# A change to a kernel

A Trainium2 kernel in Tile. Each change is traced through the code before it is run; then its result is given, and at the end why.

## The inputs

The reference program's inputs, by name, type and shape:

~~~text
L0_attn_X: float32 [4, 512, 512]
L0_attn_ln_w: float32 [512]
L0_attn_ln_b: float32 [512]
L0_attn_W_in: float32 [512, 1536]
L0_attn_W_out: float32 [512, 512]
L0_ffn_gate_w: float32 [512, 64]
L0_ffn_bias: float32 [64]
L0_ffn_w_gate: float32 [64, 512, 192]
L0_ffn_w_up: float32 [64, 512, 192]
L0_ffn_w_down: float32 [64, 192, 512]
L0_ffn_ws_gate: float32 [512, 192]
L0_ffn_ws_up: float32 [512, 192]
L0_ffn_ws_down: float32 [192, 512]
~~~

## The kernel

This version passes the check below. Parts that the changes do not touch are left out, as marked.

~~~python
import math
from contextlib import ExitStack
import concourse.bass as bass
import concourse.tile as tile
from concourse import mybir
from concourse.masks import make_identity
from concourse._compat import with_exitstack
F32 = mybir.dt.float32
BF = mybir.dt.bfloat16
U32 = mybir.dt.uint32
I32 = mybir.dt.int32
AF = mybir.ActivationFunctionType
ALU = mybir.AluOpType
AX = mybir.AxisListType
P = 128
B, S, D = 4, 512, 512
T = B * S
NT = T // P
TPB = S // P
DC = D // P
H, DH = 16, 32
HG = P // DH
NC = H // HG
ROT = DH // 2
E, K, F = 64, 6, 192
G, KG = 8, 4
EG = E // G
# ... lines 28 to 30 left out
EPS = 1e-5
SA, SB = 12, 8
XW = D + E
WS, WX = 2, 3
FC = F - P
GA = 6
# ... lines 37 to 43 stand in the diff
        if self.left:
            self.left.pop(0)[1]()
    def short(self):
        if self.left and self.left[0][0] < 1.0:
            self.take()
    def long(self, keep=0):
# ... lines 50 to 58 stand in the diff
    nc = tc.nc
    X = X.flatten_outer_dims()
    out = out.flatten_outer_dims()
    const = ctx.enter_context(tc.tile_pool(name="const", bufs=1))
    small = ctx.enter_context(tc.tile_pool(name="small", bufs=4))
    xp = ctx.enter_context(tc.tile_pool(name="xp", bufs=3))
    wp = ctx.enter_context(tc.tile_pool(name="wp", bufs=WS))
    dram = ctx.enter_context(tc.tile_pool(name="dram", bufs=1, space=bass.MemoryType.DRAM))
    gw = const.tile([P, DC, E], F32, name="gw")
    nc.scalar.dma_start(gw, gate_w.rearrange("(p c) e -> p c e", c=DC))
    bias_h = const.tile([P, E], F32, name="bias_h")
    nc.scalar.dma_start(bias_h, bias.partition_broadcast(P))
    nc.gpsimd.tensor_scalar(bias_h, bias_h, 0.5, None, ALU.add)
    wsgu = const.tile([P, 2, DC, F], F32, name="wsgu")
    wsd = const.tile([FH, 2, D], F32, name="wsd")
    lnw_b = const.tile([P, D], F32, name="lnw_b")
    lnb_b = const.tile([P, D], F32, name="lnb_b")
# ... lines 76 to 80 left out
    before = const.tile([P, P], BF, name="before")
    nc.gpsimd.affine_select(out=before, in_=ones, compare_op=ALU.is_gt, fill=0.0, base=0,
                            pattern=[[1, P]], channel_multiplier=-1)
    ones8 = const.tile([P, G, G], F32, name="ones8")
    nc.gpsimd.memset(ones8, 1.0)
    lower = const.tile([P, G, G], F32, name="lower")
    nc.gpsimd.affine_select(out=lower, in_=ones8, compare_op=ALU.is_gt, fill=0.0, base=0,
                            pattern=[[1, G], [-1, G]], channel_multiplier=0)
    digit_a = const.tile([P, SA, EG], BF, name="digit_a")
    nc.gpsimd.iota(digit_a, pattern=[[1, SA], [0, EG]], base=1, channel_multiplier=0,
                   allow_small_or_imprecise_dtypes=True)
    digit_b = const.tile([P, SB, EG], BF, name="digit_b")
    nc.gpsimd.iota(digit_b, pattern=[[1, SB], [0, EG]], base=0, channel_multiplier=0,
                   allow_small_or_imprecise_dtypes=True)
    part_1 = const.tile([P, 1], F32, name="part_1")
    nc.gpsimd.iota(part_1, pattern=[[0, 1]], base=1, channel_multiplier=1, allow_small_or_imprecise_dtypes=True)
    dump = const.tile([P, 1], F32, name="dump")
    nc.gpsimd.iota(dump, pattern=[[0, 1]], base=T + 1, channel_multiplier=1, allow_small_or_imprecise_dtypes=True)
    same = const.tile([CAP, EG], BF, name="same")
    sel = const.tile([CAP, SB, SA, SB], BF, name="sel")
    with tc.tile_pool(name="once", bufs=1) as once:
        eyes = once.tile([CAP, EG, SA], BF, name="eyes")
        nc.gpsimd.affine_select(out=eyes, in_=ones[:CAP, :EG * SA].rearrange("p (e a) -> p e a", e=EG),
                                compare_op=ALU.is_equal, fill=0.0, base=0,
                                pattern=[[-1, EG], [-EG, SA]], channel_multiplier=1)
        nc.vector.tensor_reduce(same, eyes, AX.X, ALU.max)
        band = once.tile([CAP, SA], BF, name="band")
        nc.vector.tensor_reduce(band, eyes.rearrange("p e a -> p a e"), AX.X, ALU.max)
        nc.gpsimd.memset(sel, 0.0)
        for b in range(SB):
# ... lines 111 to 141 stand in the diff
            nc.tensor.matmul(gu[:rows, :2 * F].rearrange("p (w f) -> p w f", w=2),
                             lhsT=bT[:, c, :], rhs=weights[:, :, c, :], start=c == 0, stop=c == DC - 1)
        sg = pool.tile([P, F], F32, tag="sg", name="sg")
        h = pool.tile([P, F], F32, tag="h", name="h")
        nc.scalar.activation(sg[:rows], gu[:rows, 0:F], AF.Tanh, scale=0.5)
        nc.vector.scalar_tensor_tensor(sg[:rows], sg[:rows], 1.0, gu[:rows, 0:F], ALU.add, ALU.mult)
        nc.vector.tensor_mul(h[:rows], sg[:rows], gu[:rows, F:2 * F])
        return h
    xn_d = [dram.tile([T + P, XW], F32, tag=f"xn_d{i}", name=f"xn_d{i}") for i in range(2)]
    total = [[dram.tile([T + P, D], F32, tag=f"total{i}{j}", name=f"total{i}{j}") if (i, j) != (1, 0) else out
              for j in range(2)] for i in range(2)]
    late_d = dram.tile([S, D], F32, tag="late_d", name="late_d")
    def clear(layer, tiles):
        done = [nc.sync.dma_start(total[layer][1][t * P:(t + 1) * P, :], zero[:, :D]).ins for t in tiles]
# ... lines 156 to 162 left out
    SENT = mybir.DependencyInfo(mybir.DependencyClass.Sync, mybir.DependencyReason.DATA)
# ... lines 164 to 174 left out
    def load_now(*args):
        for go in load_pair(*args):
            go()
    class Route:
        def __init__(self, layer):
            self.layer = layer
            self.before_g = const.tile([P, E], BF, tag=f"before{layer}", name="before_g")
            nc.vector.memset(self.before_g, 0.0)
            self.acc = const.tile([CAP, G, 2 * SB, EG], BF, tag="acc", name="acc")
            self.en = const.tile([CAP, E], U32, tag="en", name="en")
            self.stats, self.xn, self.xT, self.lgs, self.h, self.hT = {}, {}, {}, {}, {}, {}
            self.M, self.Ms, self.late = {}, {}, []
        def use(self, rp, psT, psM, xn_bufs, xt_bufs, span):
# ... lines 188 to 195 stand in the diff
            if g not in self.lgs:
                self.lgs[g] = self.rp.tile([P, TPB, E], F32, tag="lgs", name="lgs")
        def row(self, g, xs, i):
            t = g * TPB + i
            xn = self.rp.tile([P, D], F32, tag="xn", name="xn", bufs=self.xn_bufs)
            rs, off = self.stats.pop((g, i))
            nc.scalar.activation(xn.rearrange("p (c q) -> p q c", c=DC), xs[i].rearrange("p (q c) -> p q c", c=DC),
                                 AF.Identity, scale=rs, bias=off)
            nc.sync.dma_start(xn_d[self.layer][t * P:(t + 1) * P, 0:D], xn)
            self.xn[g, i] = xn
        def turn(self, g, i):
            xT = self.xp.tile([P, DC, P], F32, tag="xT", name="xT", bufs=self.xt_bufs)
            transposed(xT, self.xn.pop((g, i)), DC, P, P, self.psT, nc.scalar.copy)
            self.xT[g, i] = xT
        def score(self, g, i):
            lg = self.psM.tile([P, 512], F32, tag="ps", name="lg")
            for c in range(DC):
                nc.tensor.matmul(lg[:, :E], lhsT=self.xT[g, i][:, c, :], rhs=gw[:, c, :],
# ... lines 214 to 219 stand in the diff
                                           ALU.mult, ALU.add)
            gs = sb.rearrange("p t (g e) -> p (t g) e", g=G)
            m1 = rp.tile([P, TPB * G, 4], F32, tag="m1", name="m1", bufs=1)
            m2 = rp.tile([P, TPB * G, 4], F32, tag="m2", name="m2", bufs=1)
            mt = rp.tile([P, TPB * G, 2], F32, tag="mt", name="mt", bufs=1)
            nc.vector.tensor_tensor(m1, gs[:, :, 0:4], gs[:, :, 4:8], ALU.max)
            nc.vector.tensor_tensor(m2, gs[:, :, 0:4], gs[:, :, 4:8], ALU.min)
            for w in (2, 1):
                nc.vector.tensor_tensor(mt[:, :, 0:w], m1[:, :, 0:w], m1[:, :, w:2 * w], ALU.min)
# ... lines 229 to 234 stand in the diff
            own = grp.unsqueeze(3).to_broadcast([P, TPB, G, G])
            gt = rp.tile([P, TPB, G, G], F32, tag="gt", name="gt", bufs=1)
            eq = rp.tile([P, TPB, G, G], F32, tag="eq", name="eq", bufs=1)
            nc.vector.tensor_tensor(gt, other, own, ALU.is_gt)
            nc.vector.tensor_tensor(eq, other, own, ALU.is_equal)
            eqv = eq.rearrange("p t g j -> p t (g j)")
# ... lines 241 to 246 stand in the diff
            inn = rp.tile([P, TPB * G], F32, tag="inn", name="inn")
            off = rp.tile([P, TPB * G], F32, tag="off", name="off")
# ... lines 249 to 254 stand in the diff
            nc.vector.tensor_tensor(sx[:, :, :E].rearrange("p t (g e) -> p t g e", g=G),
# ... lines 256 to 261 stand in the diff
            nc.vector.memset(top[:, :, K:], BIG)
# ... lines 263 to 268 stand in the diff
            nc.vector.tensor_copy(Ms[:, 0, :], self.before_g)
            for i in range(1, TPB):
                nc.vector.tensor_add(Ms[:, i, :], Ms[:, i - 1, :], M[:, i - 1, :])
# ... lines 272 to 277 stand in the diff
            nc.vector.tensor_reduce(den, wt, AX.X, ALU.add)
            nc.vector.reciprocal(den, den)
            nc.vector.tensor_scalar(den, den, W_SCALE, None, ALU.mult)
            nc.vector.tensor_tensor(wt, wt, den.unsqueeze(2).to_broadcast([P, TPB, E]), ALU.mult)
            self.late.append((xn_d[self.layer][g * S:(g + 1) * S, D:XW].rearrange("(t p) e -> p t e", p=P), wt))
        def count(self, g):
            rp, M, Ms = self.rp, self.M.pop(g), self.Ms.pop(g)
            pp = self.psM.tile([P, 512], F32, tag="ps", name="pp")
            n = TPB * E
            nc.tensor.matmul(pp[:, :n], lhsT=before, rhs=M.rearrange("p t e -> p (t e)"), start=True, stop=False)
            nc.tensor.matmul(pp[:, :n], lhsT=ones, rhs=Ms.rearrange("p t e -> p (t e)"), start=False, stop=True)
            ppv = pp[:, :n].rearrange("p (t e) -> p t e", t=TPB)
            q = rp.tile([P, TPB, E], I32, tag="eq", name="q", bufs=1)
            nc.vector.tensor_copy(q, ppv)
            nc.vector.tensor_single_scalar(q, q, SB.bit_length() - 1, ALU.arith_shift_right)
            lo = rp.tile([P, TPB, E], BF, tag="lo", name="lo", bufs=1)
            nc.vector.scalar_tensor_tensor(lo, q, -float(SB), ppv, ALU.mult, ALU.add)
            nc.vector.scalar_tensor_tensor(M, ppv, float(CAP), M, ALU.is_lt, ALU.mult)
            hv = rp.tile([P, TPB, E], BF, tag="hv", name="hv", bufs=1)
            nc.vector.scalar_tensor_tensor(hv, q, 1.0, M, ALU.add, ALU.mult)
            self.hv, self.lo = hv, lo
        def digits(self, g, i):
            rp, n = self.rp, self.span
            hi, lo = [t[:, i:i + n, :].rearrange("p t (g e) -> p (t g) e", g=G) for t in (self.hv, self.lo)]
# ... lines 302 to 319 stand in the diff
                for q in range(h):
                    for j in range(n):
                        r = j * G + k * h + q
                        nc.tensor.matmul(ov[:, q].rearrange("p w e -> p (w e)"),
                                         lhsT=A[:, r].rearrange("p a e -> p (a e)"),
                                         rhs=V[:, r].rearrange("p w b -> p (w b)"), start=j == 0, stop=j == n - 1)
                to = self.acc[:, k * h:(k + 1) * h]
                if g + i == 0:
                    nc.vector.tensor_copy(to, ov)
                else:
                    nc.vector.tensor_tensor(to, ov, to, ALU.add)
        def finish(self):
            Z = self.rp.tile([CAP, 2, SB, G, EG], BF, tag="Z", name="Z", bufs=1)
# ... lines 333 to 351 left out
        def down(self, g, xs, i, to=None):
# ... lines 353 to 363 left out
    def experts(layer, en, extra, psA, psB, psD):
        with ExitStack() as s:
            ep = s.enter_context(tc.tile_pool(name=f"ep{layer}", bufs=2))
            rows = {}
# ... lines 368 to 374 left out
            def turn(e):
                bTs[e] = ep.tile([P, DC, CAP], F32, tag="bT", name="bT", bufs=4)
                transposed(bTs[e], rows[e], DC, P, CAP, psA, nc.vector.tensor_copy)
            def hidden(n):
                wg, wu, _ = loaded[layer, n]
# ... lines 380 to 420 left out
            turn(0)
            turn(1)
            for n in range(E // 2 + 1):
                for e in range(2 * n + GA, min(2 * n + GA + 2, E)):
                    load_rows(e)
                if n + 1 < E // 2:
                    turn(2 * n + 2)
                    turn(2 * n + 3)
                if n < E // 2:
                    hidden(n)
                if n > 0:
                    down(n - 1)
# ... lines 433 to 444 stand in the diff
            xs = []
            for t in range(NT):
                g, i = divmod(t, TPB)
                x = (rp if g == 0 else xp).tile([P, D], F32, tag=f"x{i}", name=f"x{i}", bufs=1 if g == 0 else 3)
                nc.sync.dma_start(x, X[t * P:(t + 1) * P, :])
                if i == 0:
                    xs.append([])
                xs[g].append(x)
                if t == TPB - 1:
                    nc.sync.dma_start(wsgu[:, 0], ws_gate.rearrange("(p c) f -> p c f", c=DC))
# ... lines 455 to 461 stand in the diff
                    route.row(0, xs[0], i)
                    route.turn(0, i)
                if i > 0:
                    route.score(0, i - 1)
            rest = [go for n in range(WS + WX) for go in load_pair(0, n, extra)]
            more = [lambda t=t: clear(0, (t,)) for t in range(NT + 1)]
            more += [lambda: nc.sync.dma_start(rope_sb, rope.rearrange("(i p) c -> p i c", p=P)),
                     lambda: nc.sync.dma_start(lnw_b, ln_w.partition_broadcast(P)),
                     lambda: nc.sync.dma_start(lnb_b, ln_b.partition_broadcast(P))]
            def some(n):
                for todo in (rest, more):
                    for _ in range(min(n, len(todo))):
                        todo.pop(0)()
            for g in range(B):
# ... lines 476 to 482 left out
                for i in range(TPB + 1):
                    if i > 0 and g < B - 1:
                        route.turn_h(g, i - 1)
                    if i < TPB and g < B - 1:
                        route.turn(g + 1, i)
                        route.gate(g, i)
                        route.score(g + 1, i)
                        if i + 1 < TPB:
                            route.row(g + 1, xs[g + 1], i + 1)
                    route.store()
                    some(1)
                    if i == TPB - 1:
                        route.count(g)
                    if i > 0 and g < B - 1:
# ... lines 497 to 509 stand in the diff
                if i > 0:
                    route.turn_h(B - 1, i - 1)
                    route.down(B - 1, xs[B - 1], i - 1, late_d[(i - 1) * P:i * P, :])
            route.store()
    win = []
    for n in range(4):
        if n % 2 == 0:
            slot = wp.tile([P, 4608], F32, tag="w", name="w")
        win.append(slot[:, n % 2 * DC * D:(n % 2 + 1) * DC * D].rearrange("p (c f) -> p c f", c=DC))
        src = W_out if n == 3 else W_in[:, n * D:(n + 1) * D]
        nc.sync.dma_start(win[n], src.rearrange("(c p) f -> p c f", p=P))
    with ExitStack() as s:
        qp = s.enter_context(tc.tile_pool(name="qp", bufs=2))
        ap = s.enter_context(tc.tile_pool(name="ap", bufs=2))
# ... lines 524 to 530 stand in the diff
        nc.gpsimd.memset(pick1, 1.0)
        pick = qp.tile([P, NC, P], F32, name="pick", bufs=1)
        nc.gpsimd.memset(pick, 0.0)
        for j in range(HG):
            nc.gpsimd.affine_select(out=pick[j * DH:j * DH + DH], in_=pick1[j * DH:j * DH + DH],
                                    compare_op=ALU.is_equal, fill=0.0, base=0,
                                    pattern=[[-1, NC], [0, P]], channel_multiplier=1)
# ... lines 538 to 584 stand in the diff
                    nc.tensor.matmul(pq, lhsT=lTs[i][:, c, :], rhs=win[n][:, c, :],
                                     start=c == 0, stop=c == DC - 1)
                if n == 2:
                    nc.scalar.copy(v[b][:, i, :], pq)
                    return
                qk = ap.tile([P, H, DH], F32, tag="qk", name="qk")
# ... lines 591 to 596 stand in the diff
                    nc.vector.tensor_tensor(
                        rt[:, :, o:ROT:2], qk[:, :, 1 - o:ROT:2],
                        sinb[:, o:ROT:2].unsqueeze(1).to_broadcast([P, H, ROT // 2]), ALU.mult)
                nc.vector.tensor_tensor(qk[:, :, 0:ROT], qk[:, :, 0:ROT], cosb, ALU.mult)
                nc.vector.tensor_add(qk[:, :, 0:ROT], qk[:, :, 0:ROT], rt)
            def heads(i, n):
                to = (qT, kT)[n][b][:, :, i * P:(i + 1) * P]
                if n == 0:
# ... lines 605 to 615 stand in the diff
                if i + 1 < TPB:
                    pieces.append((0.5, lambda i=i: turn(i + 1)))
                pieces.append((3.4, lambda i=i: proj(i, 2)))
# ... lines 619 to 651 stand in the diff
                    pieces.append((0.3, lambda i=i: route.turn_h(b, i - 1)))
                pieces.append((4.3, lambda i=i: gated(i)))
                if i + 1 < TPB:
# ... lines 655 to 678 stand in the diff
            for c in range(NC):
                for q in range(TPB):
                    scs = [psS.tile([P, 2, S], F32, tag="sc", name="sc") for _ in range(2)]
                    for j in range(HG):
                        rows = slice(j * DH, (j + 1) * DH)
                        nc.tensor.matmul(scs[j // 2][:, j % 2, :], lhsT=qT[b][rows, c, q * P:(q + 1) * P],
                                         rhs=kT[b][rows, c, :], start=True, stop=True)
# ... lines 686 to 691 stand in the diff
                                             bias=nmq[:, q, j * DH + c:j * DH + c + 1],
                                             accum_out=sm[:, q, j, c:c + 1])
                    pieces.long(keep)
            nc.scalar.activation(sm, sm, AF.Ln)
            nc.vector.tensor_tensor(nmv[:, :, :, 0:NC], nmv[:, :, :, 0:NC], sm, ALU.subtract)
        def rows_of_sums(b):
            nmT[b] = qp.tile([P, S], F32, tag="nmT", name="nmT", bufs=1)
            ps = psT.tile([P, 512], F32, tag="ps", name="ps_m")
            for q in range(TPB):
                nc.tensor.transpose(ps[:, q * P:(q + 1) * P], nmq[:, q, :], ident)
            nc.scalar.copy(nmT[b], ps)
        def context(b, pieces, room):
            cx = {}
            def scores(c, kt):
                scs = [psS.tile([P, 2, S], F32, tag="sc", name="sct") for _ in range(2)]
                for j in range(HG):
                    rows = slice(j * DH, (j + 1) * DH)
                    nc.tensor.matmul(scs[j // 2][:, j % 2, :], lhsT=kT[b][rows, c, kt * P:(kt + 1) * P],
                                     rhs=qT[b][rows, c, :], start=True, stop=False)
                for j in range(HG):
                    rows = slice(j * DH, j * DH + NC)
# ... lines 713 to 720 left out
            def values(c, kt, pTs):
# ... lines 722 to 727 left out
                for j in range(HG):
                    h = c * HG + j
                    nc.tensor.matmul(cx[c][j * DH:(j + 1) * DH, :], lhsT=v[b][:, kt, h * DH:(h + 1) * DH],
                                     rhs=pTs[j // 2][:, j % 2, :], start=kt == 0, stop=kt == TPB - 1)
                if kt == TPB - 1:
                    nc.vector.tensor_copy(qT[b][:, c, :], cx.pop(c))
            held = None
            for c in range(NC):
                for kt in range(TPB):
                    scs = scores(c, kt)
                    pieces.short()
                    pTs = exps(scs)
# ... lines 740 to 789 stand in the diff
                work.take()
                work.take()
            if b + 2 == B:
# ... lines 793 to 803 stand in the diff
            p[1]()
        load_now(1, 1, None)
    with ExitStack() as s:
        extra = s.enter_context(tc.tile_pool(name="wx1", bufs=WX))
        for n in range(WS, WS + WX):
            load_now(1, n, extra)
        psA = s.enter_context(tc.tile_pool(name="psA1", bufs=2, space=bass.MemoryType.PSUM))
        psB = s.enter_context(tc.tile_pool(name="psB1", bufs=2, space=bass.MemoryType.PSUM))
        psD = s.enter_context(tc.tile_pool(name="psD1", bufs=4, space=bass.MemoryType.PSUM))
        with ExitStack() as f:
            g = B - 1
            route.use(f.enter_context(tc.tile_pool(name="rp2", bufs=1)), psA, psD, TPB, TPB, TPB)
            for tiles in ((0, 1), (2, 3)):
                route.begin(g, xs[g], tiles)
                for i in tiles:
                    route.row(g, xs[g], i)
            for i in range(TPB + 1):
                if i < TPB:
                    route.turn(g, i)
                if i > 0:
                    route.score(g, i - 1)
            route.choose(g)
            for i in range(TPB):
                route.gate(g, i)
                route.turn_h(g, i)
                if i > 0:
# ... lines 830 to 835 stand in the diff
            route.store()
        experts(1, route.en, extra, psA, psB, psD)
        for t in range(NT):
            rows = slice(t * P, (t + 1) * P)
            nc.gpsimd.dma_start(out[rows, :], total[1][1][rows, :], accum_op=ALU.add, max_dma_last_dim=D)
# ... lines 841 to 843 left out
def _rope_table():
    import numpy as np
    f = np.float32
    inv = f(1.0) / np.power(f(10000.0), np.arange(0, ROT, 2, dtype=f) / f(ROT)).astype(f)
    ang = np.arange(S, dtype=f)[:, None] * inv[None, :]
# ... lines 849 to 851 left out
def kernel(**inputs):
# ... lines 853 to 861 left out
    for name, a in given.items():
        arrays[f"in_{name}_dram"] = a
        args.append(nc.dram_tensor(f"in_{name}_dram", a.shape, _mybir.dt.from_np(a.dtype), kind="ExternalInput").ap())
    args.append(nc.dram_tensor("out_0_dram", (B, S, D), _mybir.dt.float32, kind="ExternalOutput").ap())
# ... lines 866 to 869 left out
~~~

## The check

Each version is built for the chip and then run in the instruction-level simulator with its race detector on. The run must end, and the outputs must be finite and agree with the reference within bounds. A version can fail by a data race, a semaphore race, a deadlock, NaN or inf, wrong values, a read of memory that it has not written, or a refusal by the build. The simulator fills memory that was never written with NaN and refuses most reads of bytes that still belong to an earlier tile. Tile gives a tile its slot at its first write; tiles of one tag take their slots in the order in which the code first writes them, while other ready work may be reordered; a deadlock over slots is found when the kernel is built. The race detector takes semaphore waits and drains, with what follows from them, as order. Queue order serves between TensorE's matmuls and transposes, except in the row-tile case below; on another engine it does not order a compute instruction's write after an earlier compute instruction's read, whatever the distance. It also counts as data races, when nothing orders them, two engines on one PSUM bank and 32-partition quadrant, reads included; two matmuls from different row tiles of one tiling mode into one bank and quadrant; and two Pool instructions in which different Q7 cores both read or both write the same 16 partitions, the cores being counted from each operand's start partition. A wait on an engine's compute instruction covers its earlier compute instructions. Most reads of SBUF or PSUM bytes last written under another tensor's name are refused, padding included.

## Change 1, to the kernel above

~~~diff
--- before.py
+++ after.py
@@ -37,7 +37,7 @@
 W_SCALE = 0.25 * 2.5
 class Pieces:
     def __init__(self):
-        self.left = []
+        self.left, self.deferred, self.later = [], [], []
     def add(self, pieces):
         self.left.extend(pieces)
     def take(self):
@@ -50,9 +50,16 @@
         if sum(p[0] >= 1.0 for p in self.left) > keep:
             self.short()
             self.take()
+    def flush(self, n=0):
+        todo, self.deferred = self.deferred + self.later[:n], []
+        del self.later[:n]
+        for go in todo:
+            go()
     def all(self):
         while self.left:
             self.take()
+            self.flush()
+        self.flush(len(self.later))
 @with_exitstack
 def macaron_kernel(ctx: ExitStack, tc: tile.TileContext, X, ln_w, ln_b, W_in, W_out, gate_w, bias,
                    w_gate, w_up, w_down, ws_gate, ws_up, ws_down, rope, out):
@@ -111,31 +118,38 @@
             nc.gpsimd.tensor_copy(sel[:, b, :, b], band)
     zero = const.tile([P, XW], F32, name="zero")
     nc.gpsimd.memset(zero, 0.0)
-    def norm_stats(rows, own=""):
-        n = len(rows)
-        def stat(name, *dims, dtype=F32):
-            return small.tile([P, n, *dims], dtype, tag=name + own, name=name)
-        st, mv, v, c, rs = stat("st", 6), stat("mv", 2), stat("v"), stat("c"), stat("rs")
-        half = stat("half", dtype=I32)
+    def row_stats(rows, own=""):
+        mv = small.tile([P, len(rows), 2], F32, tag="mv" + own, name="mv")
         for i, r in enumerate(rows):
-            nc.vector.bn_stats(st[:, i, :], r)
-            nc.vector.bn_aggr(mv[:, i, :], st[:, i, :])
-        nc.vector.tensor_scalar(v, mv[:, :, 1], EPS, None, ALU.add)
+            st = small.tile([P, 6], F32, tag="st", name="st")
+            nc.vector.bn_stats(st, r)
+            nc.vector.bn_aggr(mv[:, i, :], st)
+        return mv
+    def rsqrt(v, n):
+        c, rs = (small.tile([P, n], F32, tag=f"{t}{n}", name=t) for t in ("c", "rs"))
+        half = small.tile([P, n], I32, tag=f"half{n}", name="half")
         nc.vector.tensor_single_scalar(half, v.bitcast(I32), 1, ALU.arith_shift_right)
         nc.vector.tensor_scalar(rs.bitcast(I32), half, -1.0, float(0x5f3759df), ALU.mult, ALU.add)
         for _ in range(3):
             nc.vector.scalar_tensor_tensor(c, rs, -0.5, rs, ALU.mult, ALU.mult)
             nc.vector.tensor_mul(c, c, v)
             nc.vector.scalar_tensor_tensor(rs, c, 1.5, rs, ALU.add, ALU.mult)
-        return mv, rs
-    def normalize(dst, src, mv, rs, i):
-        nc.vector.tensor_scalar(dst, src, mv[:, i, 0:1], rs[:, i:i + 1], ALU.subtract, ALU.mult)
+        return rs
+    def norm_stats(mv, n):
+        v = small.tile([P, n], F32, tag=f"v{n}", name="v")
+        nc.vector.tensor_scalar(v, mv[:, :, 1], EPS, None, ALU.add)
+        return rsqrt(v, n)
+    def both_stats(mv, n):
+        v = small.tile([P, 2, n], F32, tag=f"vv{n}", name="vv")
+        nc.vector.tensor_scalar(v[:, 0], mv[:, :, 1], EPS, None, ALU.add)
+        nc.vector.tensor_scalar(v[:, 1], mv[:, :, 1], 1.0 + EPS, EPS * EPS, ALU.mult, ALU.add)
+        return rsqrt(v.rearrange("p w n -> p (w n)"), 2 * n)
     def transposed(dst, src, n, w, rows, pool, copy):
         ps = pool.tile([P, 512], F32, tag="ps", name="ps_t")
         view = ps[:w, :n * rows].rearrange("p (c r) -> p c r", c=n)
         for c in range(n):
             nc.tensor.transpose(view[:, c, :], src[:, c * w:(c + 1) * w], ident[:rows, :rows])
-        copy(dst, view)
+        return copy(dst, view)
     def gate_up(bT, weights, rows, psum, pool):
         gu = psum.tile([P, 512], F32, tag="ps", name="gu")
         for c in range(DC):
@@ -188,8 +202,11 @@
             self.rp, self.psT, self.psM, self.span = rp, psT, psM, span
             self.xn_bufs, self.xt_bufs, self.xp = xn_bufs, xt_bufs, rp
         def begin(self, g, xs, tiles=range(TPB)):
-            mv, rs = norm_stats([xs[i] for i in tiles], "r")
-            off = small.tile([P, len(tiles)], F32, tag="off", name="off")
+            self.ready(g, row_stats([xs[i] for i in tiles], "r"), tiles)
+        def ready(self, g, mv, tiles=range(TPB)):
+            n = len(tiles)
+            rs = norm_stats(mv, n)
+            off = small.tile([P, n], F32, tag="off", name="off")
             self.begun = nc.vector.scalar_tensor_tensor(off, mv[:, :, 0], -1.0, rs, ALU.mult, ALU.mult).ins
             for k, i in enumerate(tiles):
                 self.stats[g, i] = rs[:, k:k + 1], off[:, k:k + 1]
@@ -214,6 +231,9 @@
                                  start=c == 0, stop=c == DC - 1)
             nc.scalar.activation(self.lgs[g][:, i, :], lg[:, :E], AF.Tanh, scale=0.5)
         def choose(self, g):
+            for _ in self.choices(g):
+                pass
+        def choices(self, g):
             rp, tanhs = self.rp, self.lgs[g]
             sb = rp.tile([P, TPB, E], F32, tag="sb", name="sb", bufs=1)
             nc.vector.scalar_tensor_tensor(sb, tanhs, 0.5, bias_h.unsqueeze(1).to_broadcast([P, TPB, E]),
@@ -229,6 +249,7 @@
                 nc.vector.tensor_tensor(m1[:, :, 0:w], m1[:, :, 0:w], m1[:, :, w:2 * w], ALU.max)
                 nc.vector.tensor_tensor(m2[:, :, 0:w], m2[:, :, 0:w], m2[:, :, w:2 * w], ALU.max)
                 nc.vector.tensor_tensor(m2[:, :, 0:w], m2[:, :, 0:w], mt[:, :, 0:w], ALU.max)
+            yield
             grp = rp.tile([P, TPB, G], F32, tag="grp", name="grp")
             nc.vector.tensor_add(grp.rearrange("p t g -> p (t g)"), m1[:, :, 0], m2[:, :, 0])
             other = grp.unsqueeze(2).to_broadcast([P, TPB, G, G])
@@ -241,6 +262,7 @@
             nc.vector.tensor_tensor(
                 eqv, eqv, lower.rearrange("p g j -> p (g j)").unsqueeze(1).to_broadcast([P, TPB, G * G]),
                 ALU.mult)
+            yield
             nc.vector.tensor_add(gt, gt, eq)
             rank = rp.tile([P, TPB, G], F32, tag="rank", name="rank")
             nc.vector.tensor_reduce(rank, gt, AX.X, ALU.add)
@@ -249,6 +271,7 @@
             rankf = rank.rearrange("p t g -> p (t g)")
             nc.vector.tensor_scalar(inn, rankf, float(KG), None, ALU.is_lt)
             nc.vector.tensor_scalar(off, rankf, float(KG), NEG, ALU.is_ge, ALU.mult)
+            yield
             nc.vector.tensor_tensor(gs, gs, inn.unsqueeze(2).to_broadcast([P, TPB * G, EG]), ALU.mult)
             sx = rp.tile([P, TPB, E + 8 - K], F32, tag="gt", name="sx", bufs=1)
             nc.vector.memset(sx[:, :, E:], BIG)
@@ -256,6 +279,7 @@
                                     sb.rearrange("p t (g e) -> p t g e", g=G),
                                     off.rearrange("p (t g) -> p t g", t=TPB).unsqueeze(3).to_broadcast([P, TPB, G, EG]),
                                     ALU.add)
+            yield
             top = rp.tile([P, TPB, 8], F32, tag="top", name="top")
             for i in range(TPB):
                 nc.vector.max(top[:, i, :], sx[:, i, :E])
@@ -263,6 +287,7 @@
             sy = rp.tile([P, TPB, E + 8 - K], F32, tag="eq", name="sy", bufs=1)
             for i in range(TPB):
                 nc.vector.match_replace(sy[:, i, :], top[:, i, :], sx[:, i, :], 0.5 * BIG)
+            yield
             M = rp.tile([P, TPB, E], BF, tag="M", name="M", bufs=2)
             nc.vector.tensor_tensor(M, sx[:, :, :E], sy[:, :, :E], ALU.not_equal)
             Ms = rp.tile([P, TPB, E], BF, tag="Ms", name="Ms", bufs=2)
@@ -272,6 +297,7 @@
             if g < NT // TPB - 1:
                 nc.vector.tensor_add(self.before_g, Ms[:, TPB - 1, :], M[:, TPB - 1, :])
             self.M[g], self.Ms[g] = M, Ms
+            yield
             wt = rp.tile([P, TPB, E], F32, tag="sb", name="wt", bufs=1)
             nc.vector.scalar_tensor_tensor(wt, tanhs, 1.0, M, ALU.add, ALU.mult)
             den = rp.tile([P, TPB], F32, tag="den", name="den")
@@ -302,18 +328,21 @@
             A = rp.tile([P, n * G, SA, EG], BF, tag="A", name="A", bufs=1)
             nc.vector.tensor_tensor(A, hi.unsqueeze(2).to_broadcast([P, n * G, SA, EG]),
                                     digit_a.unsqueeze(1).to_broadcast([P, n * G, SA, EG]), ALU.is_equal)
-            L = rp.tile([P, n * G, SB, EG], BF, tag="L", name="L", bufs=1)
+            self.L = L = rp.tile([P, n * G, SB, EG], BF, tag="L", name="L", bufs=1)
             nc.vector.tensor_tensor(L, lo.unsqueeze(2).to_broadcast([P, n * G, SB, EG]),
                                     digit_b.unsqueeze(1).to_broadcast([P, n * G, SB, EG]), ALU.is_equal)
-            V = rp.tile([P, n * G, 2, SB * EG], BF, tag="V", name="V", bufs=1)
-            Lf = L.rearrange("p t b e -> p t (b e)")
+            self.A = A
+        def tokens(self, g, i):
+            n = self.span
+            V = self.rp.tile([P, n * G, 2, SB * EG], BF, tag="V", name="V", bufs=1)
+            Lf = self.L.rearrange("p t b e -> p t (b e)")
             nc.scalar.activation(V[:, :, 0, :], Lf, AF.Copy, scale=part_1)
             for j in range(n):
                 r = slice(j * G, (j + 1) * G)
                 nc.scalar.activation(V[:, r, 1, :], Lf[:, r, :], AF.Copy, scale=float(g * TPB + i + j))
-            self.AV = A, V
+            self.V = V
         def spread(self, g, i):
-            (A, V), n, h = self.AV, self.span, G // 2
+            A, V, n, h = self.A, self.V, self.span, G // 2
             for k in range(2):
                 o = self.psM.tile([P, 512], F32, tag="ps", name="o")
                 ov = o[:CAP].rearrange("p (g w e) -> p g w e", g=h, e=EG)
@@ -433,12 +462,27 @@
                     if n + WS + WX - 1 < E // 2:
                         load_now(layer, n + WS + WX - 1, extra)
     ctx.enter_context(tc.manual_schedule(engines={mybir.EngineType.PE}))
+    xas, odds = {}, {}
+    def load(b, i):
+        x = xp.tile([P, D], F32, tag=f"x{i}", name=f"x{i}")
+        rows = slice((b * TPB + i) * P, (b * TPB + i + 1) * P)
+        nc.sync.dma_start(x, total[0][0][rows, :])
+        odds[b, i] = []
+        for more in (total[0][1][rows, :], late_d[i * P:(i + 1) * P, :])[:1 + (b == B - 1)]:
+            odd = xp.tile([P, D], F32, tag="odd", name="odd")
+            nc.sync.dma_start(odd, more)
+            odds[b, i].append(odd)
+        xas.setdefault(b, []).append(x)
+    def add(b, i):
+        for odd in odds.pop((b, i)):
+            nc.vector.tensor_add(xas[b][i], xas[b][i], odd)
     with ExitStack() as s:
         extra = s.enter_context(tc.tile_pool(name="wx0", bufs=WX))
         psA = s.enter_context(tc.tile_pool(name="psA", bufs=2, space=bass.MemoryType.PSUM))
         psB = s.enter_context(tc.tile_pool(name="psB", bufs=2, space=bass.MemoryType.PSUM))
         psD = s.enter_context(tc.tile_pool(name="psD", bufs=4, space=bass.MemoryType.PSUM))
         late = s.enter_context(tc.tile_pool(name="late", bufs=1))
+        late2 = s.enter_context(tc.tile_pool(name="late2", bufs=1))
         with ExitStack() as f:
             rp = f.enter_context(tc.tile_pool(name="rp0", bufs=2))
             f.enter_context(tc.manual_schedule(engines={mybir.EngineType.SP}))
@@ -455,7 +499,7 @@
                     nc.sync.dma_start(wsgu[:, 1], ws_up.rearrange("(p c) f -> p c f", c=DC))
                     nc.sync.dma_start(wsd, ws_down.rearrange("(c p) d -> p c d", p=FH))
             route = Route(0)
-            route.use(rp, psA, psD, 2, 2 * TPB, 2)
+            route.use(rp, psA, psD, 2, TPB + 1, 2)
             route.begin(0, xs[0])
             for i in range(TPB + 1):
                 if i < TPB:
@@ -497,13 +541,17 @@
                         route.down(g, xs[g], i - 1)
                 for i in range(0, TPB, route.span):
                     route.digits(g, i)
+                    route.tokens(g, i)
                     route.spread(g, i)
             route.finish()
             route.store()
             some(len(more))
         experts(0, route.en, extra, psA, psB, psD)
         with ExitStack() as f:
-            route.use(f.enter_context(tc.tile_pool(name="rp3", bufs=TPB)), psA, psD, 1, 1, 1)
+            f.enter_context(tc.manual_schedule(engines={mybir.EngineType.SP}))
+            route.use(late2, psA, psD, 1, 1, 1)
+            for i in range(TPB):
+                load(0, i)
             for i in range(TPB + 1):
                 if i < TPB:
                     route.gate(B - 1, i)
@@ -524,7 +572,7 @@
         rp = s.enter_context(tc.tile_pool(name="rp1", bufs=1))
         psS = s.enter_context(tc.tile_pool(name="psS", bufs=3, space=bass.MemoryType.PSUM))
         psT = s.enter_context(tc.tile_pool(name="psT", bufs=2, space=bass.MemoryType.PSUM))
-        s.enter_context(tc.manual_schedule(engines={mybir.EngineType.Activation}))
+        s.enter_context(tc.manual_schedule(engines={mybir.EngineType.Activation, mybir.EngineType.DVE}))
         route = Route(1)
         route.use(rp, psT, psT, 1, 3, 2)
         pick1 = ap.tile([P, NC, P], F32, tag="qk", name="pick1")
@@ -538,47 +586,45 @@
         nmq = qp.tile([P, TPB, P], F32, name="nmq", bufs=1)
         nc.gpsimd.memset(nmq, 0.0)
         nmv = nmq.rearrange("p q (j r) -> p q j r", j=HG)
-        xs, stats, qT, kT, v, nmT, rowed = {}, {}, {}, {}, {}, {}, {}
-        def collect(b, i):
-            x = xp.tile([P, D], F32, tag=f"x{i}", name=f"x{i}")
-            rows = slice((b * TPB + i) * P, (b * TPB + i + 1) * P)
-            nc.sync.dma_start(x, total[0][0][rows, :])
-            for more in (total[0][1][rows, :], late_d[i * P:(i + 1) * P, :])[:1 + (b == B - 1)]:
-                odd = ap.tile([P, D], F32, tag="odd", name="odd")
-                nc.sync.dma_start(odd, more)
-                nc.vector.tensor_add(x, x, odd)
-            xs.setdefault(b, []).append(x)
+        xs, stats, qT, kT, v, nmT, keyed = xas, {}, {}, {}, {}, {}, {}
+        work = Pieces()
         def places(b):
             qT[b] = qp.tile([P, DC, S], F32, tag="qT", name="qT")
             kT[b] = qp.tile([P, DC, S], F32, tag="kT", name="kT")
             v[b] = qp.tile([P, TPB, D], F32, tag="v", name="v")
-        def first(b, tiles):
-            mv, rs = norm_stats([xs[b][i] for i in tiles], "f")
-            off, up = (small.tile([P, len(tiles)], F32, tag=t, name=t) for t in ("foff", "up"))
-            nc.vector.scalar_tensor_tensor(off, mv[:, :, 0], -1.0, rs, ALU.mult, ALU.mult)
-            nc.vector.tensor_scalar(up, rs, 1.0, None, ALU.add)
+        def first(b, mv, tiles):
+            n = len(tiles)
+            rs = both_stats(mv, n)
+            off, up = (small.tile([P, n], F32, tag=f"{t}{n}", name=t) for t in ("foff", "up"))
+            nc.vector.scalar_tensor_tensor(off, mv[:, :, 0], -1.0, rs[:, 0:n], ALU.mult, ALU.mult)
+            nc.vector.tensor_scalar(up, rs[:, 0:n], 1.0, None, ALU.add)
             for k, i in enumerate(tiles):
-                stats[b, i] = [t[:, k:k + 1] for t in (rs, off, up)]
-        def norm(b, i):
-            rs, off, up = stats[b, i]
-            nc.scalar.activation(v[b][:, i, :], xs[b][i], AF.Identity, scale=rs, bias=off)
-            nc.scalar.activation(xs[b][i], xs[b][i], AF.Identity, scale=up, bias=off)
-        def second(b, tiles):
-            mv, rs = norm_stats([v[b][:, i, :] for i in tiles], "s")
-            for k, i in enumerate(tiles):
-                stats[b, i] = mv[:, k:k + 1], rs[:, k:k + 1]
-        def qkv(b, lead=True):
-            ls, lns, lTs, qks = [v[b][:, i, :] for i in range(TPB)], {}, {}, {}
+                stats[b, i] = mv[:, k, 0:1], rs[:, n + k:n + k + 1], off[:, k:k + 1], up[:, k:k + 1]
+        def summed(b):
+            held = []
+            for i in range(TPB):
+                work.later.append(lambda i=i: add(b, i))
+            for tiles in ((0, 1), (2, 3)):
+                work.later.append(lambda tiles=tiles: held.append(row_stats([xs[b][i] for i in tiles], "f")))
+            for k, tiles in enumerate(((0, 1), (2, 3))):
+                work.later.append(lambda k=k, tiles=tiles: first(b, held[k], tiles))
+        def qkv(b):
+            lns, lTs, qks = {}, {}, {}
             def row(i):
-                l, (mv, rs) = ls[i], stats[b, i]
+                if b == 0:
+                    add(b, i)
+                    first(b, row_stats(xs[b][i:i + 1], "f"), (i,))
+                while (b, i) not in stats:
+                    work.flush(1)
+                m, rr, _, _ = stats[b, i]
                 lns[i] = ap.tile([P, D], F32, tag="row", name="ln")
-                nc.vector.scalar_tensor_tensor(lns[i], l, mv[:, 0, 0:1], lnw_b, ALU.subtract, ALU.mult)
-                return nc.vector.scalar_tensor_tensor(lns[i], lns[i], rs[:, 0:1], lnb_b, ALU.mult, ALU.add).ins
+                nc.vector.scalar_tensor_tensor(lns[i], xs[b][i], m, lnw_b, ALU.subtract, ALU.mult)
+                nc.vector.scalar_tensor_tensor(lns[i], lns[i], rr, lnb_b, ALU.mult, ALU.add)
             def turn(i):
                 lTs[i] = ap.tile([P, DC, P], F32, tag="lT", name="lT")
                 transposed(lTs[i], lns.pop(i), DC, P, P, psT, nc.scalar.copy)
             def proj(i, n):
-                if n == 0 and lead and i + 1 < TPB:
+                if n == 0 and i + 1 < TPB:
                     row(i + 1)
                 pq = psT.tile([P, 512], F32, tag="ps", name="pq")
                 for c in range(DC):
@@ -591,6 +637,8 @@
                 rt = ap.tile([P, H, ROT], F32, tag="rt", name="rt")
                 qks[i, n] = qk.rearrange("p h d -> p (h d)")
                 nc.scalar.copy(qks[i, n], pq)
+                work.deferred.append(lambda: turned(i, qk, rt))
+            def turned(i, qk, rt):
                 cosb = rope_sb[:, i, 0:ROT].unsqueeze(1).to_broadcast([P, H, ROT])
                 sinb = rope_sb[:, i, ROT:2 * ROT]
                 for o in range(2):
@@ -605,11 +653,10 @@
                     transposed(to, qks.pop((i, n)), DC, P, P, psT, lambda d, f: nc.scalar.activation(
                         d, f, AF.Copy, scale=1.0 / math.sqrt(DH)))
                 else:
-                    transposed(to, qks.pop((i, n)), DC, P, P, psT, nc.scalar.copy)
-            if not lead:
-                rowed[b] = row
-            pieces = [(0.1, lambda: row(0))] if lead else []
-            pieces.append((0.5, lambda: turn(0)))
+                    keyed[b] = transposed(to, qks.pop((i, n)), DC, P, P, psT, nc.scalar.copy).ins
+                    _, _, off, up = stats[b, i]
+                    nc.scalar.activation(xs[b][i], xs[b][i], AF.Identity, scale=up, bias=off)
+            pieces = [(0.1, lambda: row(0)), (0.5, lambda: turn(0))]
             for i in range(TPB):
                 pieces.append((3.4, lambda i=i: proj(i, 0)))
                 pieces.append((3.4, lambda i=i: proj(i, 1)))
@@ -619,33 +666,40 @@
                 pieces.append((0.5, lambda i=i: heads(i, 0)))
                 pieces.append((0.5, lambda i=i: heads(i, 1)))
             return pieces
-        def project(b, then=None):
+        def project(b):
             def part(q):
                 po = psT.tile([P, 512], F32, tag="ps", name="po")
                 for c in range(NC):
                     nc.tensor.matmul(po, lhsT=qT[b][:, c, q * P:(q + 1) * P], rhs=win[3][:, c, :],
                                      start=c == 0, stop=c == NC - 1)
                 nc.vector.tensor_add(xs[b][q], xs[b][q], po)
-                if then is not None:
-                    norm(then, q)
-                    if q % 2:
-                        second(then, (q - 1, q))
             return [(3.4, lambda q=q: part(q)) for q in range(TPB)]
+        def begun(b):
+            held = []
+            for tiles in ((0, 1), (2, 3)):
+                work.later.append(lambda tiles=tiles: held.append(row_stats([xs[b][i] for i in tiles], "r")))
+            for k, tiles in enumerate(((0, 1), (2, 3))):
+                work.later.append(lambda k=k, tiles=tiles: route.ready(b, held[k], tiles))
         def behind(b, then=None):
             def scored(i):
                 route.score(b, i)
                 if i + 1 < TPB:
                     route.row(b, xs[b], i + 1)
                 else:
-                    route.choose(b)
+                    steps = route.choices(b)
+                    work.later[:0] = [lambda: next(steps, None)] * 8
             def gated(i):
                 route.store()
                 if i > 0:
                     route.down(b, xs[b], i - 1)
                 route.gate(b, i)
                 if i > 1 and then is not None:
-                    collect(then, i - 2)
-            pieces = [(0.5, lambda: route.turn(b, 0))]
+                    load(then, i - 2)
+            def first_row():
+                while (b, 0) not in route.stats:
+                    work.flush(1)
+                route.row(b, xs[b], 0)
+            pieces = [(0.1, first_row), (0.5, lambda: route.turn(b, 0))]
             for i in range(TPB):
                 pieces.append((1.4, lambda i=i: scored(i)))
                 if i > 0:
@@ -655,24 +709,26 @@
                     pieces.append((0.5, lambda i=i: route.turn(b, i + 1)))
             def last():
                 route.down(b, xs[b], TPB - 1)
+                while b not in route.M:
+                    work.flush(1)
                 route.store()
                 route.count(b)
+                if then is not None:
+                    load(then, 2)
+                    load(then, 3)
             def spread(i):
                 if i > 0:
                     route.spread(b, i - route.span)
                 if i < TPB:
                     route.digits(b, i)
-                if then is not None:
-                    if i == 0:
-                        collect(then, 2)
-                        collect(then, 3)
-                        first(then, (0, 1))
-                    elif i == 2:
-                        first(then, (2, 3))
+                if i == 0 and then is not None:
+                    summed(then)
             pieces.append((0.3, lambda: route.turn_h(b, TPB - 1)))
             pieces.append((1.7, last))
             for i in range(0, TPB + 1, route.span):
                 pieces.append((0.6, lambda i=i: spread(i)))
+                if i < TPB:
+                    pieces.append((1.0, lambda i=i: route.tokens(b, i)))
             return pieces
         def sums(b, pieces, keep):
             sm = qp.tile([P, TPB, HG, NC], F32, tag="sm", name="sm")
@@ -686,6 +742,7 @@
                     for pair in range(2):
                         nc.vector.tensor_reduce(nmv[:, q, 2 * pair:2 * pair + 2, c], scs[pair], AX.X, ALU.max,
                                                 negate=True)
+                    pieces.flush(2)
                     pieces.short()
                     for j in range(HG):
                         nc.scalar.activation(scs[j // 2][:, j % 2, :], scs[j // 2][:, j % 2, :], AF.Exp,
@@ -740,50 +797,34 @@
                     if held is not None:
                         values(*held)
                     pieces.long()
+                    pieces.flush(2)
                     held = (c, kt, pTs)
             values(*held)
-        work = Pieces()
         places(0)
-        work.add(qkv(0, False))
-        last = None
+        work.add(qkv(0))
         for i in range(TPB):
-            with ExitStack() as f:
-                if last is not None:
-                    f.enter_context(tc.issue_after(last))
-                collect(0, i)
-                first(0, (i,))
-                norm(0, i)
-                second(0, (i,))
-                last = rowed[0](i)
-        for i in range(TPB):
-            with tc.issue_after(last):
-                collect(1, i)
-        work.all()
-        with tc.issue_after(last):
-            first(1, range(TPB))
-            places(1)
-            for i in range(TPB):
-                norm(1, i)
-            second(1, range(TPB))
-        mark = small.tile([P, 1], F32, tag="mark", name="mark")
-        started = nc.vector.tensor_copy(mark, kT[0][:, DC - 1, S - 1:S]).ins
+            load(1, i)
+        while work.left:
+            work.take()
+            work.flush()
+        summed(1)
+        places(1)
         for ins in clear(1, range(NT + 1)):
-            tc.add_manual_dep(ins, started.name, SENT, reason="behind the loads of the sums")
+            tc.add_manual_dep(ins, keyed[0].name, SENT, reason="behind the loads of the sums")
         rest = (1.0, lambda: None)
         for b in range(B):
             if b > 0:
                 if b + 1 < B:
                     places(b + 1)
-                work.add(project(b - 1, b + 1 if b + 1 < B else None))
+                work.add(project(b - 1))
+                work.add([(0.1, lambda b=b: begun(b - 1))])
             if b + 1 < B:
                 work.add(qkv(b + 1))
             if b == B - 1:
-                work.add([rest, (1.0, lambda: (route.begin(b - 1, xs[b - 1]), route.row(b - 1, xs[b - 1], 0))), rest])
-                work.add(behind(b - 1))
+                work.add([rest, rest])
+            if b > 0:
+                work.add(behind(b - 1, b + 2 if b + 2 < B else None)[:1 if b < B - 1 else None])
             sums(b, work, 2)
-            if 0 < b < B - 1:
-                route.begin(b - 1, xs[b - 1])
-                route.row(b - 1, xs[b - 1], 0)
             if b < B - 1:
                 work.all()
             else:
@@ -793,11 +834,10 @@
                 load_now(1, 0, None)
             rows_of_sums(b)
             if b == 0:
-                work.add([(0.1, lambda i=i: collect(2, i)) for i in range(TPB)])
-                work.add([rest] * 4 + [(0.1, lambda: first(2, range(TPB)))])
+                work.add([(0.1, lambda i=i: load(2, i)) for i in range(TPB)])
+                work.add([rest] * 4 + [(0.1, lambda: summed(2))])
             elif b < B - 1:
-                work.add([rest, rest])
-                work.add(behind(b - 1, b + 2 if b + 2 < B else None))
+                work.add(behind(b - 1, b + 2 if b + 2 < B else None)[1:])
             context(b, work, b in (0, B - 1))
             work.all()
         for p in project(B - 1):
@@ -830,6 +870,7 @@
                     route.down(g, xs[g], i - 1)
             route.count(g)
             route.digits(g, 0)
+            route.tokens(g, 0)
             route.down(g, xs[g], TPB - 1)
             route.spread(g, 0)
             route.finish()
~~~

### Trace

1. The hunks in order.
   - `Pieces` gains `deferred`, `later` and `flush`; `all` drains both lists.
   - Norm statistics are split into `row_stats`, `rsqrt`, `norm_stats` and `both_stats`, with `small` tags `st`, `c{n}`, `half{n}`, `v{n}`, `vv{n}`. `transposed` returns its copy.
   - `begin` becomes `begin` plus `ready`.
   - `choose` becomes the generator `choices`, with six yields.
   - `digits` loses `V`, which moves to `tokens`.
   - `load` and `add` replace `collect`; `odd` moves to `xp`, three slots.
   - `late2` (bufs=1) replaces `rp3`; `xT` gets 5 slots; SP is manual in the late block.
   - DVE is manual in the attention block.
   - `first`, `summed`, `row`, `proj`, `turned`, `heads`, `project`, `begun` and `behind` are rewritten; `sums` and `context` call `flush(2)`.
   - The driver and the final block follow.

2. Statistics. `both_stats` gives rsqrt(var+eps) and rsqrt(var(1+eps)+eps²). A first norm l has variance var/(var+eps), so (x−m)·rsqrt(var+eps)/sqrt(var/(var+eps)+eps) equals (x−m)/sqrt(var(1+eps)+eps²). The fused double norm is algebraically right. The view `v.rearrange("p w n -> p (w n)")` is [128, 2n], and `rs` is [128, 2n]. `rs[:, n+k]` is the second result. Closed.

3. xT with 5 slots. Group g holds 4. `turn(g+1,0)` takes the fifth, then `gate(g,0)` on PE reads the first. The copy of `turn(g+1,1)` waits only for PE work traced earlier. No cycle there.

4. `late2` with one slot. `gate(B-1,1)` writes `h` while `h` of tile 0 is still to be transposed by `turn_h(B-1,0)`. The transposes stand on PE behind the matmuls of gate 1, which write PSUM `gu` and do not need the new `h`. The DVE multiply waits and PE does not wait on it. Closed as far as printed; the body of `down` is left out.

5. `odd` has 3 slots, and `load(0,0..3)` first writes four. Does the fourth DMA block SP for ever? It needs `add(0,0)`, which reads x0 and odd0 (both loaded earlier on SP). The only DVE instruction before it in the manual block is the `before_g` memset, into its own const tag. Stores behind that DMA on SP wait for `down`, whose DVE instruction lies outside the DVE manual block, and the add may go ahead of it. `load(1,i)` then waits for `add(0,1)` and later adds, each behind finite work. No cycle appears.

6. `x` tags in `xp` have 3 slots: groups 1, 2, 3, then b=0 takes group 1's, b=1 group 2's, b=2 group 3's, b=3 b=0's after its `down`. Its loads come from `gated` of group 1, by which time group 0 is finished. Closed.

7. The split of `V`. `tokens(b,0)` stands between `spread(0)` and `spread(2)`. `spread(2)` runs `route.spread(b,0)` with A and V of tile 0 before `digits(b,2)` replaces A. `tokens(b,2)` then makes V, and `spread(4)` uses it. Order holds.

8. `turned` is deferred; are its results in place for `heads`? `proj(i,0)` and `proj(i,1)` are followed by `proj(i,2)` and `heads`. Sums and context flush once per unit, and a unit takes at most one piece of 3.4, so q and k are rotated before their `heads`. In the prologue there is a flush after every take. Closed.

9. `choices` run through `later`. `next` 1 ends after m2, 2 after eqv, 3 after inn/off, 4 after sx, 5 after sy. `next` 6 writes M and Ms and runs `self.M[g], self.Ms[g] = M, Ms`. Only `next` 7 runs `scalar_tensor_tensor(wt, tanhs, 1.0, M, ALU.add, ALU.mult)`, the sum `den`, the reciprocal and `self.late.append`. Is `next` 7 always traced before `last` calls `count`?

10. `context(1)`, with `behind(0)[1:]`. Unit 1 takes turn 0 and scored 0; unit 2 gated 0; unit 3 turn 1 and scored 1; unit 4 turn_h 0 and gated 1; unit 5 turn 2 and scored 2; unit 6 turn_h 1 and gated 2; unit 7 turn 3 and scored 3, which puts eight `next` in front, and `flush(2)` runs 1 and 2. Unit 8 takes turn_h 2 and gated 3, then flush runs 3 and 4. Unit 9 takes turn_h 3 by `short` and `last` by `take`. In `last`, `while b not in route.M: work.flush(1)` runs 5 and 6, finds M set and stops. `route.store()` has no `wt` yet. Then `count(b)` runs, and only the flush after it runs 7.

11. Does `count` change M? Yes: `scalar_tensor_tensor(M, ppv, float(CAP), M, ALU.is_lt, ALU.mult)` writes in place. The generator's local `M` is the same tile. DVE is in manual order and the dependency is read-after-write, so `wt` reads the capacity-masked M. In the earlier order `wt` and `den` covered all six picks before the mask. The denominator now counts only surviving experts.

12. Size of the effect. `eyes` is [CAP, 8, 12] with one partition per (e, a) or alike, and the digits give SA·SB = 96 positions. The line defining CAP is left out, but as a partition count it cannot exceed 128. There are 2048·6/64 = 192 picks per expert on average, so dropping is heavy. After group 1 the average rank is already 96; in group 2 it runs from 96 to 144.

13. Group 2 timing, in `sums(3, work, 2)`. Units 1 to 4 take the project parts, 5 and 6 `begun` and the two rests, 7 first_row, turn 0 and scored 0, and so on to unit 13 scored 3. Unit 14 flushes 1 and 2 and takes gated 3. Unit 15 flushes 3 and 4, and takes turn_h 3. Three long pieces (last, tokens, tokens) remain against keep 2, so `last` is taken: 5, 6, then `count`. Unit 16 flushes 7. The same fault occurs.

14. Consequence in group 2. A token whose six experts are all past capacity has an all-zero M row, so `wt` is 0 and `den` is 0. `nc.vector.reciprocal(den, den)` gives inf, and `wt * den` is 0·inf = NaN, sent on to `xn_d`. With most experts full, such tokens are to be expected. Kept tokens get finite but too large weights, which alone breaks the result. The late store itself is harmless: a later `route.store()` follows.

15. Weighing. Slots and ordering close, with the `odd` slots the tightest place. The masked M in `wt` is certain, since it is fixed at trace time. It should show first as inf or NaN on the way, at the reciprocal and product of group 2. If no token there loses all its experts, or only outputs are examined, it would show as wrong values. The forecast is non-finite values, with wrong values close behind.

Verdict before the run: it produces NaN or inf (chance of passing: 8 in 100).

### Result

The version produced NaN or inf.

~~~text
NonfiniteError: den_7319 has 47 nonfinite elements, 9.1796875%
~~~

## Trying a fix

Steps 9 to 14 found this: `count` masks M before the seventh `next` computes `wt` and `den`. The 47 nonfinite elements of `den_7319` are 9.1796875% of 512, one [P, TPB] tile, reciprocals of zero sums. Publishing M and Ms only after `late.append` makes `last` wait.

~~~diff
--- before.py
+++ after.py
@@ -297,5 +297,4 @@
             if g < NT // TPB - 1:
                 nc.vector.tensor_add(self.before_g, Ms[:, TPB - 1, :], M[:, TPB - 1, :])
-            self.M[g], self.Ms[g] = M, Ms
             yield
             wt = rp.tile([P, TPB, E], F32, tag="sb", name="wt", bufs=1)
@@ -307,4 +306,5 @@
             nc.vector.tensor_tensor(wt, wt, den.unsqueeze(2).to_broadcast([P, TPB, E]), ALU.mult)
             self.late.append((xn_d[self.layer][g * S:(g + 1) * S, D:XW].rearrange("(t p) e -> p t e", p=P), wt))
+            self.M[g], self.Ms[g] = M, Ms
         def count(self, g):
             rp, M, Ms = self.rp, self.M.pop(g), self.Ms.pop(g)
~~~

The loop in `last` now runs step 7 before `count`, so all six picks enter `den`, and the following `route.store()` finds `wt`. Eight queued `next` calls cover the seven needed, so the loop ends. No tile or space is added. The manual DVE order shifts by five instructions, which wait for no later work. What remains is a fault the NaN hid, perhaps over the `odd` slots, the reused statistics or a race. Chance of passing: 77 in 100.

The patched version passed the check.

The run confirms the late publication: `last` now drains through `late.append` before `count`, and no nonfinite value remains. It was not run on a chip. The patch cures the fault and keeps `choices` deferred. It gives up only the chance to leave the seventh call until after `count`; where that call is still queued, `last` runs it in one go. The suspected hidden faults did not show, and the printed lines show no second place to mend.

## Why change 1 failed

The rule comes from the code: `wt` and `den` must be formed from `M` before `count` masks that tile in place, so what `last` waits for, here the entry in `route.M`, must come after them.

Before the change `choose` ran as one piece, so the weights were always traced ahead of `route.count(b)`. Manual order on DVE could not restore this, since it follows the order in which the code is traced.

A chip would be harmed (not run): the wrong order is in the program's data flow, and zero sums divide there too.

The trace in hindsight. Steps 9 to 11 decided it, and steps 10 and 13 recount correctly: calls 5 and 6 run inside `last`, and call 7 at the next flush.

Step 6 is false: "Its loads come from `gated` of group 1, by which time group 0 is finished". `behind(b - 1, b + 2 if b + 2 < B else None)` passes 3 only at b = 1, so they come from `gated` and `last` of group 0; each load follows the `down` of its own x.

Step 12 reasoned about CAP from shapes, its line being left out. Step 14 placed the zeros in group 2, which the message does not confirm. Its sentence that the late store "is harmless" is not shown for group 2: the next printed `route.store()` there stands in the final block, after the pool `rp1` that holds `wt` is closed. With the patch the store in `last` finds `wt`, so the question does not arise. The build finished, so step 5's slot deadlock on `odd` is settled, and the patched version passed with those slots unchanged.

To carry over. When a routine is cut into deferred steps, check that a consumer's drain loop waits for the last step that reads a tile, not the step that publishes it, if that consumer overwrites the tile in place.
